# Group-normalized self-attention on image tokens with fused output projection and residual

A Trainium2 kernel in raw Bass, and a series of changes to it. Each change is traced through the code, then its result is given.

The kernel normalizes eight 64-channel images in groups of two channels, runs 256-token attention per image, and adds the gamma-scaled projection to the input. Batches sit in pairs across 128 partitions; DVE, PE and Pool form the group statistics, and DVE and ACT write the normalized `H`. PE projects four copies of queries and keys, which ACT and DVE split into high and low parts, and it folds value and output weights into `WU` so that `U` already carries the projection. Per batch, PE writes scores to one of four `bank_s` banks, DVE takes row maxima, ACT exponentiates, DVE and Pool normalize into `A`, and PE transposes through `bank_t` and multiplies by `U` into `bank_o` or `bank_u`. Every engine runs its own instruction list, and counting semaphores with explicit thresholds order the sharing of buffers and banks between engines.

## The reference

~~~python
import numpy as np
import jax
import jax.numpy as jnp
def _softmax(x, axis=-1):
    return jax.nn.softmax(x, axis=axis)
def _gelu(x):
    return jax.nn.gelu(x, approximate=True)
def _silu(x):
    return jax.nn.silu(x)
def _sigmoid(x):
    return jax.nn.sigmoid(x)
def _layernorm(x, axis=-1, eps=1e-05):
    m = jnp.mean(x, axis=axis, keepdims=True)
    v = jnp.var(x, axis=axis, keepdims=True)
    return (x - m) / jnp.sqrt(v + eps)
def _scatter_add(tgt, idx, src, axis=0):
    return tgt.at[idx].add(src)
def _segment_sum(src, seg, n):
    return jax.ops.segment_sum(src, seg, n)
kernel_name = 'mk_conv_seq_d1_conv_nchw256_r4_248427'
def setup_inputs(seed: int=0):
    np.random.seed(seed)
    _w = jnp.asarray
    def _rec_inputs():
        import jax
        import jax.numpy as jnp
        _gk = jax.random.key(seed)
        x = 7.22e-05 + 1 * jax.random.normal(jax.random.fold_in(_gk, 1), (8, 64, 16, 16), jnp.float32)
        return x
    x = _rec_inputs()
    def _L0_conv_setup():
        import jax, jax.numpy as jnp
        import numpy as np
        EPS = 1e-05
        GROUPS = 32
        def group_norm(x, w, b):
            B, C, H, W = x.shape
            g = GROUPS
            xr = x.reshape(B, g, C // g, H * W)
            mean = xr.mean(axis=(2, 3), keepdims=True)
            var = xr.var(axis=(2, 3), keepdims=True)
            h = ((xr - mean) / jnp.sqrt(var + EPS)).reshape(B, C, H, W)
            return h * w[None, :, None, None] + b[None, :, None, None]
        key = jax.random.key(seed)
        ks = jax.random.split(key, 7)
        B, C, H, W = (8, 64, 16, 16)
        d = C // 8
        x = jax.random.normal(ks[0], (B, C, H, W), dtype=jnp.float32)
        norm_w = 1.0 + 0.1 * jax.random.normal(ks[1], (C,), dtype=jnp.float32)
        norm_b = 0.1 * jax.random.normal(ks[2], (C,), dtype=jnp.float32)
        s = 1.0 / np.sqrt(C)
        Wq = jax.random.normal(ks[3], (d, C), dtype=jnp.float32) * s
        Wk = jax.random.normal(ks[4], (d, C), dtype=jnp.float32) * s
        Wv = jax.random.normal(ks[5], (C, C), dtype=jnp.float32) * s
        Wproj = jax.random.normal(ks[6], (C, C), dtype=jnp.float32) * s
        gamma = jnp.full((1,), 0.5, dtype=jnp.float32)
        return {'x': x, 'norm_w': norm_w, 'norm_b': norm_b, 'Wq': Wq, 'Wk': Wk, 'Wv': Wv, 'Wproj': Wproj, 'gamma': gamma}
    _L0_conv_all = _L0_conv_setup()
    _L0_conv_in = {k: v for k, v in _L0_conv_all.items() if k in ('norm_w', 'norm_b', 'Wq', 'Wk', 'Wv', 'Wproj', 'gamma')}
    del _L0_conv_all
    return {'x': x, 'L0_conv_norm_w': _L0_conv_in['norm_w'], 'L0_conv_norm_b': _L0_conv_in['norm_b'], 'L0_conv_Wq': _L0_conv_in['Wq'], 'L0_conv_Wk': _L0_conv_in['Wk'], 'L0_conv_Wv': _L0_conv_in['Wv'], 'L0_conv_Wproj': _L0_conv_in['Wproj'], 'L0_conv_gamma': _L0_conv_in['gamma']}
def reference(x, L0_conv_norm_w, L0_conv_norm_b, L0_conv_Wq, L0_conv_Wk, L0_conv_Wv, L0_conv_Wproj, L0_conv_gamma):
    import jax
    import jax.numpy as jnp
    def _L0_conv_ref(x, norm_w, norm_b, Wq, Wk, Wv, Wproj, gamma):
        import jax, jax.numpy as jnp
        import numpy as np
        EPS = 1e-05
        GROUPS = 32
        def group_norm(x, w, b):
            B, C, H, W = x.shape
            g = GROUPS
            xr = x.reshape(B, g, C // g, H * W)
            mean = xr.mean(axis=(2, 3), keepdims=True)
            var = xr.var(axis=(2, 3), keepdims=True)
            h = ((xr - mean) / jnp.sqrt(var + EPS)).reshape(B, C, H, W)
            return h * w[None, :, None, None] + b[None, :, None, None]
        B, C, H, W = x.shape
        N = H * W
        h = group_norm(x, norm_w, norm_b)
        hf = h.reshape(B, C, N)
        d = Wq.shape[0]
        q = jnp.einsum('dc,bcn->bnd', Wq, hf)
        k = jnp.einsum('dc,bcn->bdn', Wk, hf)
        v = jnp.einsum('oc,bcn->bno', Wv, hf)
        scale = d ** (-0.5)
        attn = jax.nn.softmax(jnp.einsum('bnd,bdm->bnm', q, k) * scale, axis=-1)
        out = jnp.einsum('bnm,bmo->bno', attn, v)
        out = out.transpose(0, 2, 1).reshape(B, C, H, W)
        proj = jnp.einsum('oc,bchw->bohw', Wproj, out)
        return x + gamma[0] * proj
    def _gn(v, G=32, eps=1e-05):
        B_, C_, H_, W_ = v.shape
        g = v.reshape(B_, G, C_ // G, H_, W_)
        m = jnp.mean(g, axis=(2, 3, 4), keepdims=True)
        s = jnp.var(g, axis=(2, 3, 4), keepdims=True)
        return ((g - m) / jnp.sqrt(s + eps)).reshape(v.shape)
    def _ln_c(v, eps=1e-06):
        m = jnp.mean(v, axis=1, keepdims=True)
        s = jnp.var(v, axis=1, keepdims=True)
        return (v - m) / jnp.sqrt(s + eps)
    def _ln_t(v, eps=1e-05):
        m = jnp.mean(v, axis=-1, keepdims=True)
        s = jnp.var(v, axis=-1, keepdims=True)
        return (v - m) / jnp.sqrt(s + eps)
    def _to_tokens(v):
        B_, C_, H_, W_ = v.shape
        return v.reshape(B_, C_, H_ * W_).transpose(0, 2, 1)
    def _from_tokens(t, like):
        B_, C_, H_, W_ = like.shape
        return t.transpose(0, 2, 1).reshape(B_, C_, H_, W_)
    x = _L0_conv_ref(x, L0_conv_norm_w, L0_conv_norm_b, L0_conv_Wq, L0_conv_Wk, L0_conv_Wv, L0_conv_Wproj, L0_conv_gamma)
    return x
_drawn_inputs = setup_inputs
def setup_inputs(seed=0):
    import zlib
    import numpy as np
    out = dict(_drawn_inputs(seed))
    spreads = {}
    factors = {'L0_conv_norm_w': 2.878}
    for name, (base, spread) in spreads.items():
        noise = np.random.default_rng([zlib.crc32(name.encode()), seed]).standard_normal(out[name].shape)
        drawn = base * np.exp(spread * noise) if base else spread * noise
        out[name] = jnp.asarray(drawn.astype(out[name].dtype))
    for name, factor in factors.items():
        out[name] = (out[name] * factor).astype(out[name].dtype)
    return out
~~~

## The kernel

This version passes the check below.

~~~python
from contextlib import ExitStack
import concourse.bass as bass
from concourse import mybir
ALU = mybir.AluOpType
ACT = mybir.ActivationFunctionType
AX_X = mybir.AxisListType.X
F32 = mybir.dt.float32
F32R = mybir.dt.float32r
BF16 = mybir.dt.bfloat16
B, C, HH, WW = 8, 64, 16, 16
N = HH * WW
GROUPS = 32
CPG = C // GROUPS
D = C // 8
EPS = 1e-5
SCALE = float(D) ** -0.5
P = 128
PAIRS = B // 2
QUADS = B // 4
PARTS = 4
ROWS = PARTS * D
NH = N // P
NORM_W, NORM_B, GAMMA, QMASK, KMASK = range(5)
WQ = KMASK + 1
WK = WQ + 2 * ROWS
WV = WK + 2 * ROWS
WPROJ = WV + P
PACK_COLS = WPROJ + P
WARM = (3968, 640, 1536, 512, 1024)
def build_attention(nc, x, pack, out):
    x_pairs = x.rearrange("(j s) c n -> j (s c) n", s=2)
    out_pairs = out.rearrange("(j s) c n -> j (s c) n", s=2)
    with ExitStack() as ctx:
        def sb(name, shape, dt=F32):
            return ctx.enter_context(nc.sbuf_tensor(name, shape, dt))
        def bank(name):
            return ctx.enter_context(nc.psum_tensor(name, [P, 512], F32))
        def sem(name):
            return ctx.enter_context(nc.semaphore(name))
        X = sb("X", [P, PAIRS, N])
        par = sb("par", [P, PACK_COLS])
        zeros = sb("zeros", [P, 512], BF16)
        neg_half_g = sb("neg_half_g", [P, P])
        ident = sb("ident", [P, P])
        exponent = sb("exponent", [P, 2])
        warm_exp = sb("warm_exp", [P, 1])
        stats = sb("stats", [P, PAIRS, 6])
        mv = sb("mv", [P, PAIRS, 2])
        dev = sb("dev", [P, PAIRS])
        dev2 = sb("dev2", [P, PAIRS])
        var = sb("var", [P, PAIRS])
        negm_w = sb("negm_w", [P, PAIRS])
        rstd = sb("rstd", [P, PAIRS])
        mul = sb("mul", [P, PAIRS])
        add = sb("add", [P, PAIRS])
        H = sb("H", [P, PAIRS, N])
        WU = sb("WU", [P, P])
        QKhi = sb("QKhi", [P, QUADS, 2 * N], F32R)
        Qs = sb("Qs", [P, QUADS, N], F32R)
        Ks = sb("Ks", [P, QUADS, N], F32R)
        WQS = sb("WQS", [P, 2 * ROWS])
        U = sb("U", [P, PAIRS, NH, P])
        negmax = sb("negmax", [P, B, NH])
        den = sb("den", [P, B, NH])
        rec = sb("rec", [P, B, NH])
        E = sb("E", [P, B, NH, N])
        A = sb("A", [P, B, NH, N])
        AT = sb("AT", [P, B, NH, N])
        Y = sb("Y", [P, PAIRS, N])
        bank_t = [bank("t0"), bank("t1")]
        bank_q, bank_k = bank_t
        bank_s = [bank(f"s{i}") for i in range(4)]
        bank_u = bank("bank_u")
        bank_o = bank("bank_o")
        bank_gn = [bank_s[3], bank_s[2]]
        bank_m = bank_o
        last = PAIRS - 1
        outputs = [(p, slice(0, N), (bank_o, bank_u)[p % 2]) for p in range(last)]
        outputs += [(last, slice(0, P), bank_u), (last, slice(P, N), bank_o)]
        x_in = [sem(f"x_in{j}") for j in range(PAIRS)]
        par_in = sem("par_in")
        zeros_set, neg_g_set, ident_set = sem("zeros_set"), sem("neg_g_set"), sem("ident_set")
        exponent_set, wq_scaled, pool_chain = sem("exponent_set"), sem("wq_scaled"), sem("pool_chain")
        stats_done, mv_done, group_stats = sem("stats_done"), sem("mv_done"), sem("group_stats")
        dev_done, dev2_done, var_done, negm_w_done = sem("dev_done"), sem("dev2_done"), sem("var_done"), sem("negm_w_done")
        rstd_done, mul_done, add_done = sem("rstd_done"), sem("mul_done"), sem("add_done")
        h_dve, h_act = sem("h_dve"), sem("h_act")
        wu_ready, wu_kept = sem("wu_ready"), sem("wu_kept")
        qk_ready, qk_high, qk_stacked = sem("qk_ready"), sem("qk_high"), sem("qk_stacked")
        u_ready, u_kept = sem("u_ready"), sem("u_kept")
        s_ready, max_done, exp_done = sem("s_ready"), sem("max_done"), sem("exp_done")
        rec_done, normed_even, normed_odd = sem("rec_done"), sem("normed_even"), sem("normed_odd")
        turned, at_even, at_odd = sem("turned"), sem("at_even"), sem("at_odd")
        pv_ready = sem("pv_ready")
        y_done, y_out = sem("y_done"), sem("y_out")
        block = ctx.enter_context(nc.Block())
        @block.sync
        def _(sp):
            for j in (0, 2):
                sp.dma_start(X[:, j, :], x_pairs[j]).then_inc(x_in[j], 16)
            for j in range(last):
                sp.wait_ge(y_done, j + 1)
                sp.dma_start(out_pairs[j], Y[:, j, :]).then_inc(y_out, 16)
            for h in range(NH):
                tokens = slice(h * P, (h + 1) * P)
                sp.wait_ge(y_done, PAIRS + h)
                sp.dma_start(out_pairs[last][:, tokens], Y[:, last, tokens]).then_inc(y_out, 16)
            sp.wait_ge(y_out, 16 * (last + NH))
        @block.gpsimd
        def _(pool):
            nc.gpsimd.memset(ident[:], 0.0).then_inc(pool_chain, 1)
            nc.gpsimd.memset(neg_half_g[:], -1.0 / CPG).then_inc(pool_chain, 1)
            pool.wait_ge(pool_chain, 1)
            nc.gpsimd.affine_select(out=ident[:], in_=ident[:], compare_op=ALU.not_equal, fill=1.0, base=0,
                                    pattern=[[-1, P]], channel_multiplier=1).then_inc(ident_set, 1)
            blocks = neg_half_g[:].rearrange("p (g c) -> p g c", c=CPG)
            pool.wait_ge(pool_chain, 2)
            nc.gpsimd.affine_select(out=blocks, in_=blocks, compare_op=ALU.is_ge, fill=0.0, base=0,
                                    pattern=[[-CPG, P // CPG], [0, CPG]], channel_multiplier=1).then_inc(pool_chain, 1)
            pool.wait_ge(pool_chain, 3)
            nc.gpsimd.affine_select(out=blocks, in_=blocks, compare_op=ALU.is_ge, fill=0.0, base=CPG - 1,
                                    pattern=[[CPG, P // CPG], [0, CPG]], channel_multiplier=-1).then_inc(neg_g_set, 1)
            nc.gpsimd.memset(exponent[:], -0.5).then_inc(exponent_set, 1)
            pool.wait_ge(par_in, 16)
            nc.gpsimd.tensor_scalar(WQS[:], par[:, WQ:WQ + 2 * ROWS], SCALE, None, ALU.mult).then_inc(wq_scaled, 1)
            pool.wait_ge(exponent_set, 1)
            for q in range(QUADS):
                two = slice(2 * q, 2 * q + 2)
                pool.wait_ge(var_done, q + 1)
                nc.gpsimd.tensor_tensor(rstd[:, two], var[:, two], exponent[:], ALU.pow).then_inc(rstd_done, 1)
            for b in range(1, B, 2):
                pool.wait_ge(rec_done, b + 1)
                for h in range(NH):
                    nc.gpsimd.tensor_scalar(A[:, b, h, :], E[:, b, h, :], rec[:, b, h:h + 1], None,
                                            ALU.mult).then_inc(normed_odd, 1)
        @block.scalar
        def _(act):
            for j in (1, 3):
                act.dma_start(X[:, j, :], x_pairs[j]).then_inc(x_in[j], 16)
            act.dma_start(par[:], pack).then_inc(par_in, 16)
            act.wait_ge(zeros_set, 1)
            nc.scalar.activation(warm_exp[:], zeros[:, 0:1], ACT.Exp)
            def keep_high(q):
                for t, src in enumerate((bank_q, bank_k)):
                    act.wait_ge(qk_ready, 2 * q + t + 1)
                    nc.scalar.copy(QKhi[:, q, t * N:(t + 1) * N], src[:, 0:N]).then_inc(qk_high, 1)
            def norm_odd(q):
                j = 2 * q + 1
                act.wait_ge(mul_done, q + 1)
                act.wait_ge(add_done, 2 * q + 1)
                act.wait_ge(x_in[j], 16)
                nc.scalar.activation(H[:, j, :], X[:, j, :], ACT.Identity, bias=add[:, j:j + 1],
                                     scale=mul[:, j:j + 1]).then_inc(h_act, 1)
            def keep_u(q):
                act.wait_ge(u_ready, q + 1)
                nc.scalar.copy(U[:, 2 * q:2 * q + 2, :, :].rearrange("p j h c -> p (j h c)"), bank_u[:]).then_inc(u_kept, 1)
            def exps(b):
                act.wait_ge(max_done, b + 1)
                for h in range(NH):
                    nc.scalar.activation(E[:, b, h, :], bank_s[b % 4][:, h * N:(h + 1) * N], ACT.Exp,
                                         bias=negmax[:, b, h:h + 1], accum_out=den[:, b, h:h + 1]).then_inc(exp_done, 1)
            def keep_turned(b):
                act.wait_ge(turned, b + 1)
                nc.scalar.copy(AT[:, b, :, :].rearrange("p m n -> p (m n)"),
                               bank_t[b % 2][:]).then_inc((at_even, at_odd)[b % 2], 1)
            def keep_wu():
                act.wait_ge(wu_ready, 1)
                nc.scalar.activation(WU[:], bank_m[:, 0:P], ACT.Copy,
                                     scale=par[:, GAMMA:GAMMA + 1]).then_inc(wu_kept, 1)
            norm_odd(0)
            keep_wu()
            norm_odd(1)
            keep_high(0)
            keep_u(0)
            keep_high(1)
            keep_u(1)
            exps(0)
            exps(1)
            for b in range(2, B):
                exps(b)
                keep_turned(b - 2)
            keep_turned(B - 2)
        @block.vector
        def _(dve):
            nc.vector.memset(zeros[:], 0.0).then_inc(zeros_set, 1)
            def channel_stats(q):
                for j in (2 * q, 2 * q + 1):
                    dve.wait_ge(x_in[j], 16)
                    nc.vector.bn_stats(stats[:, j, :], X[:, j, :]).then_inc(stats_done, 1)
                for j in (2 * q, 2 * q + 1):
                    dve.wait_ge(stats_done, j + 1)
                    nc.vector.bn_aggr(mv[:, j, :], stats[:, j, :]).then_inc(mv_done, 1)
            def group_var(q):
                two = slice(2 * q, 2 * q + 2)
                dve.wait_ge(group_stats, q + 1)
                neg = bank_gn[q][:, 0:4].rearrange("p (j t) -> p t j", t=2)
                nc.vector.tensor_tensor(dev[:, two], neg[:, 0, :], mv[:, two, 0], ALU.add).then_inc(dev_done, 1)
                dve.wait_ge(dev_done, q + 1)
                nc.vector.tensor_tensor(dev2[:, two], dev[:, two], dev[:, two], ALU.mult).then_inc(dev2_done, 1)
                dve.wait_ge(dev2_done, q + 1)
                nc.vector.scalar_tensor_tensor(out=var[:, two], in0=dev2[:, two], scalar=EPS, in1=neg[:, 1, :],
                                               op0=ALU.add, op1=ALU.subtract).then_inc(var_done, 1)
                if q == 0:
                    dve.wait_ge(par_in, 16)
                nc.vector.tensor_scalar(negm_w[:, two], neg[:, 0, :], par[:, NORM_W:NORM_W + 1], None,
                                        ALU.mult).then_inc(negm_w_done, 1)
            def affine(q):
                j = 2 * q
                dve.wait_ge(rstd_done, q + 1)
                nc.vector.tensor_scalar(mul[:, j:j + 2], rstd[:, j:j + 2], par[:, NORM_W:NORM_W + 1], None,
                                        ALU.mult).then_inc(mul_done, 1)
                dve.wait_ge(negm_w_done, q + 1)
                for i in (1, 0):
                    nc.vector.tensor_scalar(add[:, j + i:j + i + 1], negm_w[:, j + i:j + i + 1],
                                            rstd[:, j + i:j + i + 1], par[:, NORM_B:NORM_B + 1], ALU.mult,
                                            ALU.add).then_inc(add_done, 1)
                dve.wait_ge(mul_done, q + 1)
                dve.wait_ge(add_done, 2 * q + 2)
                nc.vector.tensor_scalar(H[:, j, :], X[:, j, :], mul[:, j:j + 1], add[:, j:j + 1], ALU.mult,
                                        ALU.add).then_inc(h_dve, 1)
            def stack(q):
                for t, (dst, src, mask) in enumerate(((Qs, bank_q, QMASK), (Ks, bank_k, KMASK))):
                    dve.wait_ge(qk_high, 2 * q + t + 1)
                    nc.vector.scalar_tensor_tensor(out=dst[:, q, :], in0=QKhi[:, q, t * N:(t + 1) * N].bitcast(F32),
                                                   scalar=par[:, mask:mask + 1], in1=src[:, 0:N],
                                                   op0=ALU.mult, op1=ALU.add).then_inc(qk_stacked, 1)
            def row_max(b):
                dve.wait_ge(s_ready, b + 1)
                nc.vector.tensor_reduce(negmax[:, b, :], bank_s[b % 4][:].rearrange("p (h m) -> p h m", h=NH),
                                        AX_X, ALU.max, negate=True).then_inc(max_done, 1)
            def reciprocal(b):
                dve.wait_ge(exp_done, NH * (b + 1))
                nc.vector.reciprocal(rec[:, b, :], den[:, b, :]).then_inc(rec_done, 1)
            def normalize(b):
                dve.wait_ge(rec_done, b + 1)
                for h in range(NH):
                    nc.vector.tensor_scalar(A[:, b, h, :], E[:, b, h, :], rec[:, b, h:h + 1], None,
                                            ALU.mult).then_inc(normed_even, 1)
            def keep_turned(b):
                dve.wait_ge(turned, b + 1)
                nc.vector.tensor_copy(AT[:, b, :, :].rearrange("p m n -> p (m n)"), bank_t[b % 2][:]).then_inc(at_odd, 1)
            def residual(n):
                p, tokens, bank = outputs[n]
                dve.wait_ge(pv_ready, n + 1)
                nc.vector.tensor_tensor(Y[:, p, tokens], bank[:, tokens], X[:, p, tokens],
                                        ALU.add).then_inc(y_done, 1)
            channel_stats(0)
            channel_stats(1)
            group_var(0)
            group_var(1)
            affine(0)
            affine(1)
            stack(0)
            for p in range(PAIRS):
                row_max(2 * p)
                row_max(2 * p + 1)
                if p == 0:
                    stack(1)
                if p >= 2:
                    residual(p - 2)
                reciprocal(2 * p)
                normalize(2 * p)
                reciprocal(2 * p + 1)
            residual(last - 1)
            keep_turned(B - 1)
            for h in range(NH):
                residual(last + h)
        @block.tensor
        def _(pe):
            pe.wait_ge(zeros_set, 1)
            def keep_warm(stage, bank):
                left = WARM[stage]
                while left > 0:
                    n = min(left, 512)
                    nc.tensor.matmul(bank[:, 0:n], zeros[:, 0:P], zeros[:, 0:n], start=True, stop=True)
                    left -= n
            def weights_u():
                pe.wait_ge(par_in, 16)
                nc.tensor.matmul(bank_m[:, 0:P], par[:, WV:WV + P], par[:, WPROJ:WPROJ + P], start=True,
                                 stop=True).then_inc(wu_ready, 1)
            def group_stats_of(q):
                if q == 0:
                    pe.wait_ge(neg_g_set, 1)
                pe.wait_ge(mv_done, 2 * q + 2)
                nc.tensor.matmul(bank_gn[q][:, 0:4], neg_half_g[:],
                                 mv[:, 2 * q:2 * q + 2, :].rearrange("p j t -> p (j t)"), start=True,
                                 stop=True).then_inc(group_stats, 1)
            def project_qk(q):
                if q == 0:
                    pe.wait_ge(wq_scaled, 1)
                pe.wait_ge(h_dve, q + 1)
                pe.wait_ge(h_act, q + 1)
                if q >= 1:
                    pe.wait_ge(qk_stacked, 2 * q)
                for dst, w in ((bank_q, WQS[:]), (bank_k, par[:, WK:WK + 2 * ROWS])):
                    for i, j in enumerate((2 * q, 2 * q + 1)):
                        mm = nc.tensor.matmul(dst[2 * ROWS * i:2 * ROWS * (i + 1), 0:N], w, H[:, j, :], start=True, stop=True)
                    mm.then_inc(qk_ready, 1)
            def project_u(q):
                if q == 0:
                    pe.wait_ge(wu_kept, 1)
                else:
                    pe.wait_ge(u_kept, q)
                for i, j in enumerate((2 * q, 2 * q + 1)):
                    for h in range(NH):
                        k = (i * NH + h) * P
                        mm = nc.tensor.matmul(bank_u[:, k:k + P], H[:, j, h * P:(h + 1) * P], WU[:], start=True,
                                              stop=True)
                mm.then_inc(u_ready, 1)
            def scores_by_query(p):
                if p % 2 == 0:
                    pe.wait_ge(qk_stacked, p + 2)
                for b in (2 * p, 2 * p + 1):
                    if p >= 2:
                        pe.wait_ge(exp_done, NH * (b - 3))
                    r = ROWS * (b % 4)
                    for h in range(NH):
                        mm = nc.tensor.matmul(bank_s[b % 4][:, h * N:(h + 1) * N],
                                              Qs[r:r + ROWS, b // 4, h * P:(h + 1) * P], Ks[r:r + ROWS, b // 4, :],
                                              start=True, stop=True)
                    mm.then_inc(s_ready, 1)
            def turn_attention(b):
                if b == 0:
                    pe.wait_ge(ident_set, 1)
                    pe.wait_ge(qk_stacked, 2 * QUADS)
                if b >= 2:
                    pe.wait_ge((at_even, at_odd)[b % 2], b // 2)
                for h in range(NH):
                    pe.wait_ge((normed_even, normed_odd)[b % 2], NH * (b // 2) + h + 1)
                    for m in range(NH):
                        mm = nc.tensor.transpose(bank_t[b % 2][:, m * N + h * P:m * N + (h + 1) * P],
                                                 A[:, b, h, m * P:(m + 1) * P], ident[:])
                mm.then_inc(turned, 1)
            def weigh_values(n):
                p, tokens, bank = outputs[n]
                pe.wait_ge(at_even, p + 1)
                pe.wait_ge(at_odd, p + 1)
                if p % 2 == 0:
                    pe.wait_ge(u_kept, p // 2 + 1)
                if n == 0:
                    pe.wait_ge(wu_kept, 1)
                if n == 1:
                    pe.wait_ge(u_kept, QUADS)
                if n >= 2:
                    pe.wait_ge(y_done, n - 1)
                for m in range(NH):
                    for i in range(2):
                        mm = nc.tensor.matmul(bank[i * C:(i + 1) * C, tokens], U[:, p, m, i * C:(i + 1) * C],
                                              AT[:, 2 * p + i, m, tokens], start=(m == 0), stop=(m == NH - 1))
                mm.then_inc(pv_ready, 1)
            keep_warm(0, bank_s[0])
            group_stats_of(0)
            keep_warm(1, bank_s[0])
            group_stats_of(1)
            keep_warm(2, bank_s[0])
            weights_u()
            project_qk(0)
            project_u(0)
            keep_warm(3, bank_s[0])
            scores_by_query(0)
            project_qk(1)
            project_u(1)
            scores_by_query(1)
            for p in range(last):
                turn_attention(2 * p)
                turn_attention(2 * p + 1)
                if p + 2 < PAIRS:
                    scores_by_query(p + 2)
                weigh_values(p)
            turn_attention(2 * last)
            turn_attention(2 * last + 1)
            for h in range(NH):
                weigh_values(last + h)
def pack_parameters(norm_w, norm_b, Wq, Wk, Wv, Wproj, gamma, np):
    pack = np.zeros((P, PACK_COLS), np.float32)
    part = (np.arange(P) % ROWS) // D
    pack[:, QMASK] = np.where(part >= 2, -1.0, 0.0)
    pack[:, KMASK] = np.where(part % 2 == 1, -1.0, 0.0)
    for s in range(2):
        rows = slice(s * C, (s + 1) * C)
        pack[rows, NORM_W], pack[rows, NORM_B] = norm_w, norm_b
        for part in range(PARTS):
            k = s * ROWS + part * D
            pack[rows, WQ + k:WQ + k + D] = Wq.T
            pack[rows, WK + k:WK + k + D] = Wk.T
        pack[rows, WV + s * C:WV + (s + 1) * C] = Wv
        pack[rows, WPROJ + s * C:WPROJ + (s + 1) * C] = Wproj.T
    pack[:, GAMMA] = gamma[0]
    return pack
def kernel(x, L0_conv_norm_w, L0_conv_norm_b, L0_conv_Wq, L0_conv_Wk, L0_conv_Wv, L0_conv_Wproj, L0_conv_gamma):
    import numpy as np
    import concourse.bacc as bacc
    from concourse.bass_utils import run_bass_kernel_spmd
    x = np.ascontiguousarray(x).reshape(B, C, N)
    pack = pack_parameters(*(np.asarray(v) for v in (L0_conv_norm_w, L0_conv_norm_b, L0_conv_Wq, L0_conv_Wk,
                                                      L0_conv_Wv, L0_conv_Wproj, L0_conv_gamma)), np)
    nc = bacc.Bacc("TRN2", target_bir_lowering=False, num_devices=1)
    arrays = {"x_dram": x, "pack_dram": pack}
    args = [nc.dram_tensor(name, v.shape, F32, kind="ExternalInput").ap() for name, v in arrays.items()]
    out = nc.dram_tensor("out_dram", (B, C, N), F32, kind="ExternalOutput").ap()
    build_attention(nc, *args, out)
    got = run_bass_kernel_spmd(nc, [arrays], core_ids=[0])
    return got.results[0]["out_dram"].reshape(B, C, HH, WW)
~~~

## The check

Each version is built for the chip and then run in the instruction-level simulator with its race detector on. The run must end, and the outputs must be finite and agree with the reference within bounds. A version can fail by a data race (a PSUM bank conflict among them), a semaphore race, a deadlock, NaN or inf, wrong values, a read of memory that it has not written, or a refusal by the build. The simulator fills memory that was never written with NaN and refuses most reads of bytes that still belong to an earlier tile.

## Change 1, to the kernel above

~~~diff
--- before.py
+++ after.py
@@ -251,16 +251,16 @@
             affine(0)
             affine(1)
             stack(0)
-            for p in range(PAIRS):
-                row_max(2 * p)
-                row_max(2 * p + 1)
-                if p == 0:
-                    stack(1)
-                if p >= 2:
-                    residual(p - 2)
-                reciprocal(2 * p)
-                normalize(2 * p)
-                reciprocal(2 * p + 1)
+            row_max(0)
+            row_max(1)
+            stack(1)
+            for b in range(B):
+                reciprocal(b)
+                if b + 2 < B:
+                    row_max(b + 2)
+                normalize(b)
+                if b % 2 == 1 and b >= 5:
+                    residual(b // 2 - 2)
             residual(last - 1)
             keep_turned(B - 1)
             for h in range(NH):
~~~

The DVE loop now runs per batch, calling `reciprocal(b)` and `normalize(b)` for every `b` and `row_max(b + 2)` where `b + 2 < B`, while the Pool loop and the PE waits stay as printed. Two things are to be checked: whether each `A[:, b, h, :]` is written by one engine before its transposes read it, and whether the `normed_even` count in `turn_attention` is reached only after that batch's own `normalize`.

On DVE, `for b in range(B):` calls `normalize(b)` for all eight batches, and each call writes `A[:, b, h, :]` for h = 0 and 1 after `dve.wait_ge(rec_done, b + 1)`. On Pool, `for b in range(1, B, 2):` writes the same slices for b = 1, 3, 5, 7 after `pool.wait_ge(rec_done, b + 1)`. For b = 1 both waits name `rec_done` 2, which `reciprocal(1)` supplies ahead of both writes. Nothing after that point orders the two, so `A[:, 1, 0, :]` has two unordered writers: a race. They store the same product, so this overlap alone need not change a value.

The count is a second fault, and it does endanger values. Every `normalize` adds 2 to `normed_even`, so batch 1 brings it to 4. `turn_attention(2)` waits for 3 and 4, and may therefore transpose `A[:, 2, h, :]` before `normalize(2)` writes it. The double write is met first, because `turn_attention(1)` precedes `turn_attention(2)` on PE and waits for `normed_odd` 1, which Pool's write of batch 1 carries.

Verdict: it fails with a data race.

Result: the version failed with a data race.

~~~text
RaceCondition: Single-core race (core 0)
WRITE(A) without proper synchronization with prior op WRITE(A) which is DVE instruction #38, but this WRITE is only synchronized with DVE instructions through #36.
Prior Instruction I-238 : DVE TensorScalarPtr wait:S[rec_done]>=2 out=[dt.float32@A_set+512:[[4096, 128], [1, 256]]] in=[dt.float32@E_set+512:[[4096, 128], [1, 256]], dt.float32@rec_set+2:[[16, 128], [1, 1]]] op0=AluOpType.mult reverse0=False op1=AluOpType.bypass reverse1=False apply_transpose=False is_tensor_scalar_addr=False is_scalar_tensor_tensor=False is_tensor_tensor_scan=False negate_second_output=False  update:S[normed_even]++1
[cut]
~~~

## Change 2, to the kernel above

This one passes the check and is taken as given; some later changes start from it.

~~~diff
--- before.py
+++ after.py
@@ -89,7 +89,7 @@
         qk_ready, qk_high, qk_stacked = sem("qk_ready"), sem("qk_high"), sem("qk_stacked")
         u_ready, u_kept = sem("u_ready"), sem("u_kept")
         s_ready, max_done, exp_done = sem("s_ready"), sem("max_done"), sem("exp_done")
-        rec_done, normed_even, normed_odd = sem("rec_done"), sem("normed_even"), sem("normed_odd")
+        rec_done, normed = sem("rec_done"), sem("normed")
         turned, at_even, at_odd = sem("turned"), sem("at_even"), sem("at_odd")
         pv_ready = sem("pv_ready")
         y_done, y_out = sem("y_done"), sem("y_out")
@@ -128,11 +128,6 @@
                 two = slice(2 * q, 2 * q + 2)
                 pool.wait_ge(var_done, q + 1)
                 nc.gpsimd.tensor_tensor(rstd[:, two], var[:, two], exponent[:], ALU.pow).then_inc(rstd_done, 1)
-            for b in range(1, B, 2):
-                pool.wait_ge(rec_done, b + 1)
-                for h in range(NH):
-                    nc.gpsimd.tensor_scalar(A[:, b, h, :], E[:, b, h, :], rec[:, b, h:h + 1], None,
-                                            ALU.mult).then_inc(normed_odd, 1)
         @block.scalar
         def _(act):
             for j in (1, 3):
@@ -140,10 +135,9 @@
             act.dma_start(par[:], pack).then_inc(par_in, 16)
             act.wait_ge(zeros_set, 1)
             nc.scalar.activation(warm_exp[:], zeros[:, 0:1], ACT.Exp)
-            def keep_high(q):
-                for t, src in enumerate((bank_q, bank_k)):
-                    act.wait_ge(qk_ready, 2 * q + t + 1)
-                    nc.scalar.copy(QKhi[:, q, t * N:(t + 1) * N], src[:, 0:N]).then_inc(qk_high, 1)
+            def keep_high(q, t):
+                act.wait_ge(qk_ready, 2 * q + t + 1)
+                nc.scalar.copy(QKhi[:, q, t * N:(t + 1) * N], (bank_q, bank_k)[t][:, 0:N]).then_inc(qk_high, 1)
             def norm_odd(q):
                 j = 2 * q + 1
                 act.wait_ge(mul_done, q + 1)
@@ -170,12 +164,14 @@
             norm_odd(0)
             keep_wu()
             norm_odd(1)
-            keep_high(0)
+            keep_high(0, 0)
+            keep_high(0, 1)
             keep_u(0)
-            keep_high(1)
+            keep_high(1, 0)
+            exps(0)
+            keep_high(1, 1)
+            exps(1)
             keep_u(1)
-            exps(0)
-            exps(1)
             for b in range(2, B):
                 exps(b)
                 keep_turned(b - 2)
@@ -235,7 +231,7 @@
                 dve.wait_ge(rec_done, b + 1)
                 for h in range(NH):
                     nc.vector.tensor_scalar(A[:, b, h, :], E[:, b, h, :], rec[:, b, h:h + 1], None,
-                                            ALU.mult).then_inc(normed_even, 1)
+                                            ALU.mult).then_inc(normed, 1)
             def keep_turned(b):
                 dve.wait_ge(turned, b + 1)
                 nc.vector.tensor_copy(AT[:, b, :, :].rearrange("p m n -> p (m n)"), bank_t[b % 2][:]).then_inc(at_odd, 1)
@@ -251,16 +247,16 @@
             affine(0)
             affine(1)
             stack(0)
-            for p in range(PAIRS):
-                row_max(2 * p)
-                row_max(2 * p + 1)
-                if p == 0:
-                    stack(1)
-                if p >= 2:
-                    residual(p - 2)
-                reciprocal(2 * p)
-                normalize(2 * p)
-                reciprocal(2 * p + 1)
+            row_max(0)
+            row_max(1)
+            stack(1)
+            for b in range(B):
+                reciprocal(b)
+                if b + 2 < B:
+                    row_max(b + 2)
+                normalize(b)
+                if b % 2 == 1 and b >= 5:
+                    residual(b // 2 - 2)
             residual(last - 1)
             keep_turned(B - 1)
             for h in range(NH):
@@ -326,7 +322,7 @@
                 if b >= 2:
                     pe.wait_ge((at_even, at_odd)[b % 2], b // 2)
                 for h in range(NH):
-                    pe.wait_ge((normed_even, normed_odd)[b % 2], NH * (b // 2) + h + 1)
+                    pe.wait_ge(normed, NH * b + h + 1)
                     for m in range(NH):
                         mm = nc.tensor.transpose(bank_t[b % 2][:, m * N + h * P:m * N + (h + 1) * P],
                                                  A[:, b, h, m * P:(m + 1) * P], ident[:])
@@ -361,14 +357,13 @@
             project_qk(1)
             project_u(1)
             scores_by_query(1)
-            for p in range(last):
-                turn_attention(2 * p)
-                turn_attention(2 * p + 1)
+            for p in range(PAIRS):
                 if p + 2 < PAIRS:
                     scores_by_query(p + 2)
-                weigh_values(p)
-            turn_attention(2 * last)
-            turn_attention(2 * last + 1)
+                turn_attention(2 * p)
+                if p >= 1:
+                    weigh_values(p - 1)
+                turn_attention(2 * p + 1)
             for h in range(NH):
                 weigh_values(last + h)
 def pack_parameters(norm_w, norm_b, Wq, Wk, Wv, Wproj, gamma, np):
~~~

## Change 3, on top of change 2

~~~diff
--- before.py
+++ after.py
@@ -141,7 +141,7 @@
             def norm_odd(q):
                 j = 2 * q + 1
                 act.wait_ge(mul_done, q + 1)
-                act.wait_ge(add_done, 2 * q + 1)
+                act.wait_ge(add_done, (1, 4)[q])
                 act.wait_ge(x_in[j], 16)
                 nc.scalar.activation(H[:, j, :], X[:, j, :], ACT.Identity, bias=add[:, j:j + 1],
                                      scale=mul[:, j:j + 1]).then_inc(h_act, 1)
~~~

The `add_done` threshold in `norm_odd` becomes 1 for the first quad and 4 for the second. Two things are to be checked: whether each threshold is reached only after the `add` column that `norm_odd` reads has been written, and whether `affine(1)` can bring `add_done` to 4 without waiting on anything that follows `norm_odd(1)`.

`affine(q)` writes its columns under `for i in (1, 0):`, one `add_done` per instruction. `affine(0)`, with j = 0, writes column 1 for count 1 and column 0 for count 2. `affine(1)`, with j = 2, writes column 3 for count 3 and column 2 for count 4. All four come from DVE, whose queue is strict FIFO. `norm_odd(0)` reads `add[:, 1:2]` at count 1, and `norm_odd(1)` reads `add[:, 3:4]` at count 4, one past the count that column 3 carries. `mul_done` at q + 1 covers `mul`, since one instruction writes both columns of a quad.

To reach 4, `affine(1)` needs `rstd_done` 2 and `negm_w_done` 2. Pool's `rstd` needs `var_done` 2 from `group_var(1)`, which needs `group_stats` 2, which PE gives after `mv_done` 4 from `channel_stats(1)`. The loads issued by ACT stand ahead of `norm_odd(0)`. DVE first waits for ACT's arithmetic in `stack(0)`, through `qk_high`, and `stack(0)` follows `affine(1)`. So nothing that feeds count 4 sits behind `norm_odd(1)`.

Verdict: it passes the check.

Result: the version passed the check.

## Change 4, on top of change 2

This one passes the check and is taken as given; some later changes start from it.

~~~diff
--- before.py
+++ after.py
@@ -26,7 +26,8 @@
 WV = WK + 2 * ROWS
 WPROJ = WV + P
 PACK_COLS = WPROJ + P
-WARM = (3968, 640, 1536, 512, 1024)
+ADD_ORDER = ((1, 0), (0, 1))
+WARM = (3500, 640, 1536, 256, 1024)
 def build_attention(nc, x, pack, out):
     x_pairs = x.rearrange("(j s) c n -> j (s c) n", s=2)
     out_pairs = out.rearrange("(j s) c n -> j (s c) n", s=2)
~~~

## Change 5, on top of change 4

~~~diff
--- before.py
+++ after.py
@@ -85,7 +85,7 @@
         stats_done, mv_done, group_stats = sem("stats_done"), sem("mv_done"), sem("group_stats")
         dev_done, dev2_done, var_done, negm_w_done = sem("dev_done"), sem("dev2_done"), sem("var_done"), sem("negm_w_done")
         rstd_done, mul_done, add_done = sem("rstd_done"), sem("mul_done"), sem("add_done")
-        h_dve, h_act = sem("h_dve"), sem("h_act")
+        h_even, h_act = sem("h_even"), sem("h_act")
         wu_ready, wu_kept = sem("wu_ready"), sem("wu_kept")
         qk_ready, qk_high, qk_stacked = sem("qk_ready"), sem("qk_high"), sem("qk_stacked")
         u_ready, u_kept = sem("u_ready"), sem("u_kept")
@@ -129,6 +129,10 @@
                 two = slice(2 * q, 2 * q + 2)
                 pool.wait_ge(var_done, q + 1)
                 nc.gpsimd.tensor_tensor(rstd[:, two], var[:, two], exponent[:], ALU.pow).then_inc(rstd_done, 1)
+            pool.wait_ge(mul_done, 2)
+            pool.wait_ge(add_done, 3)
+            nc.gpsimd.tensor_scalar(H[:, 2, :], X[:, 2, :], mul[:, 2:3], add[:, 2:3], ALU.mult,
+                                    ALU.add).then_inc(h_even, 1)
         @block.scalar
         def _(act):
             for j in (1, 3):
@@ -180,20 +184,22 @@
         @block.vector
         def _(dve):
             nc.vector.memset(zeros[:], 0.0).then_inc(zeros_set, 1)
-            def channel_stats(q):
-                for j in (2 * q, 2 * q + 1):
-                    dve.wait_ge(x_in[j], 16)
-                    nc.vector.bn_stats(stats[:, j, :], X[:, j, :]).then_inc(stats_done, 1)
-                for j in (2 * q, 2 * q + 1):
-                    dve.wait_ge(stats_done, j + 1)
-                    nc.vector.bn_aggr(mv[:, j, :], stats[:, j, :]).then_inc(mv_done, 1)
-            def group_var(q):
-                two = slice(2 * q, 2 * q + 2)
+            def channel_stats(j):
+                dve.wait_ge(x_in[j], 16)
+                nc.vector.bn_stats(stats[:, j, :], X[:, j, :]).then_inc(stats_done, 1)
+            def channel_mean_var(j):
+                dve.wait_ge(stats_done, j + 1)
+                nc.vector.bn_aggr(mv[:, j, :], stats[:, j, :]).then_inc(mv_done, 1)
+            def of_quad(q):
+                return slice(2 * q, 2 * q + 2), bank_gn[q][:, 0:4].rearrange("p (j t) -> p t j", t=2)
+            def group_deviation(q):
+                two, neg = of_quad(q)
                 dve.wait_ge(group_stats, q + 1)
-                neg = bank_gn[q][:, 0:4].rearrange("p (j t) -> p t j", t=2)
                 nc.vector.tensor_tensor(dev[:, two], neg[:, 0, :], mv[:, two, 0], ALU.add).then_inc(dev_done, 1)
                 dve.wait_ge(dev_done, q + 1)
                 nc.vector.tensor_tensor(dev2[:, two], dev[:, two], dev[:, two], ALU.mult).then_inc(dev2_done, 1)
+            def group_var(q):
+                two, neg = of_quad(q)
                 dve.wait_ge(dev2_done, q + 1)
                 nc.vector.scalar_tensor_tensor(out=var[:, two], in0=dev2[:, two], scalar=EPS, in1=neg[:, 1, :],
                                                op0=ALU.add, op1=ALU.subtract).then_inc(var_done, 1)
@@ -207,14 +213,15 @@
                 nc.vector.tensor_scalar(mul[:, j:j + 2], rstd[:, j:j + 2], par[:, NORM_W:NORM_W + 1], None,
                                         ALU.mult).then_inc(mul_done, 1)
                 dve.wait_ge(negm_w_done, q + 1)
-                for i in (1, 0):
+                for i in ADD_ORDER[q]:
                     nc.vector.tensor_scalar(add[:, j + i:j + i + 1], negm_w[:, j + i:j + i + 1],
                                             rstd[:, j + i:j + i + 1], par[:, NORM_B:NORM_B + 1], ALU.mult,
                                             ALU.add).then_inc(add_done, 1)
-                dve.wait_ge(mul_done, q + 1)
-                dve.wait_ge(add_done, 2 * q + 2)
-                nc.vector.tensor_scalar(H[:, j, :], X[:, j, :], mul[:, j:j + 1], add[:, j:j + 1], ALU.mult,
-                                        ALU.add).then_inc(h_dve, 1)
+            def norm_first():
+                dve.wait_ge(mul_done, 1)
+                dve.wait_ge(add_done, 2)
+                nc.vector.tensor_scalar(H[:, 0, :], X[:, 0, :], mul[:, 0:1], add[:, 0:1], ALU.mult,
+                                        ALU.add).then_inc(h_even, 1)
             def stack(q):
                 for t, (dst, src, mask) in enumerate(((Qs, bank_q, QMASK), (Ks, bank_k, KMASK))):
                     dve.wait_ge(qk_high, 2 * q + t + 1)
@@ -243,9 +250,18 @@
                                         ALU.add).then_inc(y_done, 1)
             channel_stats(0)
             channel_stats(1)
+            channel_mean_var(0)
+            channel_mean_var(1)
+            channel_stats(2)
+            group_deviation(0)
             group_var(0)
+            channel_stats(3)
+            channel_mean_var(2)
+            channel_mean_var(3)
+            affine(0)
+            group_deviation(1)
+            norm_first()
             group_var(1)
-            affine(0)
             affine(1)
             stack(0)
             row_max(0)
@@ -285,7 +301,7 @@
             def project_qk(q):
                 if q == 0:
                     pe.wait_ge(wq_scaled, 1)
-                pe.wait_ge(h_dve, q + 1)
+                pe.wait_ge(h_even, q + 1)
                 pe.wait_ge(h_act, q + 1)
                 if q >= 1:
                     pe.wait_ge(qk_stacked, 2 * q)
~~~

Normalization of `H[:, 2, :]` moves to Pool, the DVE statistics steps are interleaved across quads, and `affine` takes its column order from `ADD_ORDER`. Two things are to be checked: whether each `add_done` threshold, in `norm_odd` and on Pool, implies that the `add` column read there is written, and whether `h_even`, incremented by two engines, reaches each count in the order `project_qk` assumes.

`norm_odd` waits for `add_done` at `2 * q + 1`, that is 1 and 3. `affine(0)` follows `ADD_ORDER[0]`, `(1, 0)`: column 1 carries count 1 and column 0 carries count 2. `norm_odd(0)` reads column 1 at 1, and `norm_first` reads column 0 at 2; both are written. `affine(1)` follows `(0, 1)` with j = 2: column 2 carries count 3 and column 3 carries count 4. Pool's wait for 3 covers `add[:, 2:3]`.

`norm_odd(1)` has j = 3 and reads `add[:, 3:4]` as its bias once `add_done` is 3. The DVE write of that column is the instruction that carries count 4. ACT's other waits, `mul_done` 2 and `x_in[3]` 16, are satisfied ahead of that write. The read and the write are unordered, a data race on `add`, and ACT may form `H[:, 3, :]` from a bias not yet stored, on a chip too.

`h_even` itself holds: `norm_first` gives 1, and Pool adds the second count only after `add_done` 3 from `affine(1)`, later on DVE's strict FIFO queue.

Verdict: it fails with a data race.

Result: the version failed with a data race.

~~~text
RaceCondition: Single-core race (core 0)
READ(add) without proper synchronization with prior op WRITE(add) which is DVE instruction #24, but this READ is only synchronized with DVE instructions through #23.
Prior Instruction I-201 : DVE TensorScalarPtr out=[dt.float32@add_set+3:[[4, 128], [1, 1]]] in=[dt.float32@negm_w_set+3:[[4, 128], [1, 1]], dt.float32@rstd_set+3:[[4, 128], [1, 1]], dt.float32@par_set+1:[[389, 128], [1, 1]]] op0=AluOpType.mult reverse0=False op1=AluOpType.add reverse1=False apply_transpose=False is_tensor_scalar_addr=False is_scalar_tensor_tensor=False is_tensor_tensor_scan=False negate_second_output=False  update:S[add_done]++1
[cut]
~~~

## Change 6, to the kernel above

~~~diff
--- before.py
+++ after.py
@@ -72,11 +72,10 @@
         bank_s = [bank(f"s{i}") for i in range(4)]
         bank_u = bank("bank_u")
         bank_o = bank("bank_o")
+        bank_pv = [bank_o, bank_u]
         bank_gn = [bank_s[3], bank_s[2]]
         bank_m = bank_o
         last = PAIRS - 1
-        outputs = [(p, slice(0, N), (bank_o, bank_u)[p % 2]) for p in range(last)]
-        outputs += [(last, slice(0, P), bank_u), (last, slice(P, N), bank_o)]
         x_in = [sem(f"x_in{j}") for j in range(PAIRS)]
         par_in = sem("par_in")
         zeros_set, neg_g_set, ident_set = sem("zeros_set"), sem("neg_g_set"), sem("ident_set")
@@ -239,10 +238,9 @@
             def keep_turned(b):
                 dve.wait_ge(turned, b + 1)
                 nc.vector.tensor_copy(AT[:, b, :, :].rearrange("p m n -> p (m n)"), bank_t[b % 2][:]).then_inc(at_odd, 1)
-            def residual(n):
-                p, tokens, bank = outputs[n]
-                dve.wait_ge(pv_ready, n + 1)
-                nc.vector.tensor_tensor(Y[:, p, tokens], bank[:, tokens], X[:, p, tokens],
+            def residual(p, tokens, n):
+                dve.wait_ge(pv_ready, n)
+                nc.vector.tensor_tensor(Y[:, p, tokens], bank_pv[p % 2][:, tokens], X[:, p, tokens],
                                         ALU.add).then_inc(y_done, 1)
             channel_stats(0)
             channel_stats(1)
@@ -257,14 +255,14 @@
                 if p == 0:
                     stack(1)
                 if p >= 2:
-                    residual(p - 2)
+                    residual(p - 2, slice(0, N), p - 1)
                 reciprocal(2 * p)
                 normalize(2 * p)
                 reciprocal(2 * p + 1)
-            residual(last - 1)
+            residual(last - 1, slice(0, N), last)
             keep_turned(B - 1)
             for h in range(NH):
-                residual(last + h)
+                residual(last, slice(h * P, (h + 1) * P), PAIRS + h)
         @block.tensor
         def _(pe):
             pe.wait_ge(zeros_set, 1)
@@ -331,21 +329,20 @@
                         mm = nc.tensor.transpose(bank_t[b % 2][:, m * N + h * P:m * N + (h + 1) * P],
                                                  A[:, b, h, m * P:(m + 1) * P], ident[:])
                 mm.then_inc(turned, 1)
-            def weigh_values(n):
-                p, tokens, bank = outputs[n]
+            def weigh_values(p, tokens):
                 pe.wait_ge(at_even, p + 1)
                 pe.wait_ge(at_odd, p + 1)
                 if p % 2 == 0:
                     pe.wait_ge(u_kept, p // 2 + 1)
-                if n == 0:
+                if p == 0:
                     pe.wait_ge(wu_kept, 1)
-                if n == 1:
+                if p == 1:
                     pe.wait_ge(u_kept, QUADS)
-                if n >= 2:
-                    pe.wait_ge(y_done, n - 1)
+                if p >= 2:
+                    pe.wait_ge(y_done, p - 1)
                 for m in range(NH):
                     for i in range(2):
-                        mm = nc.tensor.matmul(bank[i * C:(i + 1) * C, tokens], U[:, p, m, i * C:(i + 1) * C],
+                        mm = nc.tensor.matmul(bank_pv[p % 2][i * C:(i + 1) * C, tokens], U[:, p, m, i * C:(i + 1) * C],
                                               AT[:, 2 * p + i, m, tokens], start=(m == 0), stop=(m == NH - 1))
                 mm.then_inc(pv_ready, 1)
             keep_warm(0, bank_s[0])
@@ -366,11 +363,11 @@
                 turn_attention(2 * p + 1)
                 if p + 2 < PAIRS:
                     scores_by_query(p + 2)
-                weigh_values(p)
+                weigh_values(p, slice(0, N))
             turn_attention(2 * last)
             turn_attention(2 * last + 1)
             for h in range(NH):
-                weigh_values(last + h)
+                weigh_values(last, slice(h * P, (h + 1) * P))
 def pack_parameters(norm_w, norm_b, Wq, Wk, Wv, Wproj, gamma, np):
     pack = np.zeros((P, PACK_COLS), np.float32)
     part = (np.arange(P) % ROWS) // D
~~~

The `outputs` table goes away; each pair's output bank becomes `bank_pv[p % 2]`, so both token halves of the last pair use `bank_u`. Two things are to be checked: whether the `y_done` wait of `p - 1` covers every earlier reader of the bank being written, and whether the second half's matmuls are kept apart from the `residual` read of the first half in `bank_u`.

`y_done` rises by one per `residual`. Pair 2 writes `bank_pv[0]`, that is `bank_o`, after `y_done` 1, when pair 0's residual has read it. Pair 3 writes `bank_u` after `y_done` 2, when pair 1's residual has read it. For pairs 0 and 1, `wu_kept` 1 and `u_kept` 2 cover ACT's reads of these banks. The wait covers the readers of earlier pairs.

For pair 3, `weigh_values` runs twice, both times into `bank_u` and with the same waits: `at_even` 4, `at_odd` 4, `y_done` 2. The first call writes columns 0 to 127 and gives `pv_ready` 4. The second finds its waits met and goes straight on to columns 128 to 255. DVE's residual for h = 0 waits for `pv_ready` 4 and reads `bank_u[:, 0:128]` on all 128 partitions, while PE writes partitions 0 to 63 and 64 to 127. The Trainium skill, page "PSUM — Partial Sum Buffer", states that two engines in one bank and quadrant at once collide, disjoint columns included, and that such a read returns wrong data. Nothing separates these accesses, so they race on the chip too.

Verdict: it fails with a data race.

Result: the version failed with a data race.

~~~text
PsumBankConflict: PSUM bank conflict (core 0): DVE READ(bank_u) and the earlier PE WRITE(bank_u) both use PSUM bank 6, partitions 0-31, and nothing orders them: the earlier instruction is PE instruction #100 and engine DVE is only synchronized with PE instructions through #97. Two engines may not access one 2048-byte PSUM bank within the same 32-partition quadrant at the same time, reads included and whether or not their bytes overlap (here partitions 0-63 on PE and 0-127 on DVE): the bank is one single-ported RAM per partition and the hardware does not arbitrate. On trn2 the NEFF runs to completion and NRT reports TRAINIUM_NC_ERROR_TYPE_PSUM_COLLISION (NRT_EXEC_COMPLETED_WITH_ERR, code 1004), a colliding read can return corrupted data and a colliding Activation or DVE write is mostly dropped; measured for every pairing of a PE write, an Activation read or write and a DVE read or write in one block, clean across quadrants and across banks. Order the two with a semaphore wait, or put them on different banks. (neuron-cc's scheduler fences such pairs, in a pass concourse does not run; Tile serializes the accesses to each PSUM bank.)
[cut]
~~~

## Change 7, on top of change 4

~~~diff
--- before.py
+++ after.py
@@ -85,7 +85,7 @@
         stats_done, mv_done, group_stats = sem("stats_done"), sem("mv_done"), sem("group_stats")
         dev_done, dev2_done, var_done, negm_w_done = sem("dev_done"), sem("dev2_done"), sem("var_done"), sem("negm_w_done")
         rstd_done, mul_done, add_done = sem("rstd_done"), sem("mul_done"), sem("add_done")
-        h_dve, h_act = sem("h_dve"), sem("h_act")
+        h_even, h_act = sem("h_even"), sem("h_act")
         wu_ready, wu_kept = sem("wu_ready"), sem("wu_kept")
         qk_ready, qk_high, qk_stacked = sem("qk_ready"), sem("qk_high"), sem("qk_stacked")
         u_ready, u_kept = sem("u_ready"), sem("u_kept")
@@ -129,6 +129,10 @@
                 two = slice(2 * q, 2 * q + 2)
                 pool.wait_ge(var_done, q + 1)
                 nc.gpsimd.tensor_tensor(rstd[:, two], var[:, two], exponent[:], ALU.pow).then_inc(rstd_done, 1)
+            pool.wait_ge(mul_done, 2)
+            pool.wait_ge(add_done, 3)
+            nc.gpsimd.tensor_scalar(H[:, 2, :], X[:, 2, :], mul[:, 2:3], add[:, 2:3], ALU.mult,
+                                    ALU.add).then_inc(h_even, 1)
         @block.scalar
         def _(act):
             for j in (1, 3):
@@ -142,7 +146,7 @@
             def norm_odd(q):
                 j = 2 * q + 1
                 act.wait_ge(mul_done, q + 1)
-                act.wait_ge(add_done, 2 * q + 1)
+                act.wait_ge(add_done, (1, 4)[q])
                 act.wait_ge(x_in[j], 16)
                 nc.scalar.activation(H[:, j, :], X[:, j, :], ACT.Identity, bias=add[:, j:j + 1],
                                      scale=mul[:, j:j + 1]).then_inc(h_act, 1)
@@ -180,20 +184,22 @@
         @block.vector
         def _(dve):
             nc.vector.memset(zeros[:], 0.0).then_inc(zeros_set, 1)
-            def channel_stats(q):
-                for j in (2 * q, 2 * q + 1):
-                    dve.wait_ge(x_in[j], 16)
-                    nc.vector.bn_stats(stats[:, j, :], X[:, j, :]).then_inc(stats_done, 1)
-                for j in (2 * q, 2 * q + 1):
-                    dve.wait_ge(stats_done, j + 1)
-                    nc.vector.bn_aggr(mv[:, j, :], stats[:, j, :]).then_inc(mv_done, 1)
-            def group_var(q):
-                two = slice(2 * q, 2 * q + 2)
+            def channel_stats(j):
+                dve.wait_ge(x_in[j], 16)
+                nc.vector.bn_stats(stats[:, j, :], X[:, j, :]).then_inc(stats_done, 1)
+            def channel_mean_var(j):
+                dve.wait_ge(stats_done, j + 1)
+                nc.vector.bn_aggr(mv[:, j, :], stats[:, j, :]).then_inc(mv_done, 1)
+            def of_quad(q):
+                return slice(2 * q, 2 * q + 2), bank_gn[q][:, 0:4].rearrange("p (j t) -> p t j", t=2)
+            def group_deviation(q):
+                two, neg = of_quad(q)
                 dve.wait_ge(group_stats, q + 1)
-                neg = bank_gn[q][:, 0:4].rearrange("p (j t) -> p t j", t=2)
                 nc.vector.tensor_tensor(dev[:, two], neg[:, 0, :], mv[:, two, 0], ALU.add).then_inc(dev_done, 1)
                 dve.wait_ge(dev_done, q + 1)
                 nc.vector.tensor_tensor(dev2[:, two], dev[:, two], dev[:, two], ALU.mult).then_inc(dev2_done, 1)
+            def group_var(q):
+                two, neg = of_quad(q)
                 dve.wait_ge(dev2_done, q + 1)
                 nc.vector.scalar_tensor_tensor(out=var[:, two], in0=dev2[:, two], scalar=EPS, in1=neg[:, 1, :],
                                                op0=ALU.add, op1=ALU.subtract).then_inc(var_done, 1)
@@ -207,14 +213,15 @@
                 nc.vector.tensor_scalar(mul[:, j:j + 2], rstd[:, j:j + 2], par[:, NORM_W:NORM_W + 1], None,
                                         ALU.mult).then_inc(mul_done, 1)
                 dve.wait_ge(negm_w_done, q + 1)
-                for i in (1, 0):
+                for i in ADD_ORDER[q]:
                     nc.vector.tensor_scalar(add[:, j + i:j + i + 1], negm_w[:, j + i:j + i + 1],
                                             rstd[:, j + i:j + i + 1], par[:, NORM_B:NORM_B + 1], ALU.mult,
                                             ALU.add).then_inc(add_done, 1)
-                dve.wait_ge(mul_done, q + 1)
-                dve.wait_ge(add_done, 2 * q + 2)
-                nc.vector.tensor_scalar(H[:, j, :], X[:, j, :], mul[:, j:j + 1], add[:, j:j + 1], ALU.mult,
-                                        ALU.add).then_inc(h_dve, 1)
+            def norm_first():
+                dve.wait_ge(mul_done, 1)
+                dve.wait_ge(add_done, 2)
+                nc.vector.tensor_scalar(H[:, 0, :], X[:, 0, :], mul[:, 0:1], add[:, 0:1], ALU.mult,
+                                        ALU.add).then_inc(h_even, 1)
             def stack(q):
                 for t, (dst, src, mask) in enumerate(((Qs, bank_q, QMASK), (Ks, bank_k, KMASK))):
                     dve.wait_ge(qk_high, 2 * q + t + 1)
@@ -243,9 +250,18 @@
                                         ALU.add).then_inc(y_done, 1)
             channel_stats(0)
             channel_stats(1)
+            channel_mean_var(0)
+            channel_mean_var(1)
+            channel_stats(2)
+            group_deviation(0)
             group_var(0)
+            channel_stats(3)
+            channel_mean_var(2)
+            channel_mean_var(3)
+            affine(0)
+            group_deviation(1)
+            norm_first()
             group_var(1)
-            affine(0)
             affine(1)
             stack(0)
             row_max(0)
@@ -285,7 +301,7 @@
             def project_qk(q):
                 if q == 0:
                     pe.wait_ge(wq_scaled, 1)
-                pe.wait_ge(h_dve, q + 1)
+                pe.wait_ge(h_even, q + 1)
                 pe.wait_ge(h_act, q + 1)
                 if q >= 1:
                     pe.wait_ge(qk_stacked, 2 * q)
~~~

Pool now normalizes `H[:, 2, :]`, DVE statistics are interleaved across quads, `affine` follows `ADD_ORDER`, and `norm_odd` waits for `add_done` at 1 and 4. Two things are to be checked: whether every `add_done` threshold guarantees the `add` column its waiter reads, and whether `h_even`, shared by DVE and Pool, lets `project_qk` start only after the needed `H` rows are written.

`affine(0)` uses `ADD_ORDER[0]`, `(1, 0)`: `add` column 1 carries count 1 and column 0 carries count 2. `affine(1)` uses `(0, 1)`: column 2 carries 3 and column 3 carries 4. The readers match one by one: `norm_odd(0)` reads column 1 at 1, `norm_first` column 0 at 2, Pool column 2 at 3, and `norm_odd(1)` column 3 at 4. `mul_done` 1 and 2 each cover both `mul` columns of a quad. Pool's `X[:, 2, :]` is loaded, because DVE waited for `x_in[2]` in `channel_stats(2)`, well before count 3.

`norm_first` adds one to `h_even`, and Pool adds one after `mul_done` 2 and `add_done` 3. Both of those come from `affine(1)`, behind `norm_first` on DVE. The Trainium skill, page "PSUM — Partial Sum Buffer", states that VectorE's queue is strict FIFO, and `group_var(1)` and the wait for Pool's `rstd_done` 2 stand between the two. So `h_even` 1 means `H[:, 0, :]` and 2 adds `H[:, 2, :]`, while `h_act` 1 and 2 cover `H[:, 1, :]` and `H[:, 3, :]`. Pool's new wait follows both `rstd` instructions, so `affine(1)` has its `rstd_done` 2 and no cycle forms.

Verdict: it passes the check.

Result: the version passed the check.

## Change 8, on top of change 4

~~~diff
--- before.py
+++ after.py
@@ -85,7 +85,7 @@
         stats_done, mv_done, group_stats = sem("stats_done"), sem("mv_done"), sem("group_stats")
         dev_done, dev2_done, var_done, negm_w_done = sem("dev_done"), sem("dev2_done"), sem("var_done"), sem("negm_w_done")
         rstd_done, mul_done, add_done = sem("rstd_done"), sem("mul_done"), sem("add_done")
-        h_dve, h_act = sem("h_dve"), sem("h_act")
+        h_even, h_act = sem("h_even"), sem("h_act")
         wu_ready, wu_kept = sem("wu_ready"), sem("wu_kept")
         qk_ready, qk_high, qk_stacked = sem("qk_ready"), sem("qk_high"), sem("qk_stacked")
         u_ready, u_kept = sem("u_ready"), sem("u_kept")
@@ -129,6 +129,10 @@
                 two = slice(2 * q, 2 * q + 2)
                 pool.wait_ge(var_done, q + 1)
                 nc.gpsimd.tensor_tensor(rstd[:, two], var[:, two], exponent[:], ALU.pow).then_inc(rstd_done, 1)
+            pool.wait_ge(mul_done, 2)
+            pool.wait_ge(add_done, 3)
+            nc.gpsimd.tensor_scalar(H[:, 2, :], X[:, 2, :], mul[:, 2:3], add[:, 2:3], ALU.mult,
+                                    ALU.add).then_inc(h_even, 1)
         @block.scalar
         def _(act):
             for j in (1, 3):
@@ -142,7 +146,7 @@
             def norm_odd(q):
                 j = 2 * q + 1
                 act.wait_ge(mul_done, q + 1)
-                act.wait_ge(add_done, 2 * q + 1)
+                act.wait_ge(add_done, (1, 4)[q])
                 act.wait_ge(x_in[j], 16)
                 nc.scalar.activation(H[:, j, :], X[:, j, :], ACT.Identity, bias=add[:, j:j + 1],
                                      scale=mul[:, j:j + 1]).then_inc(h_act, 1)
@@ -180,20 +184,22 @@
         @block.vector
         def _(dve):
             nc.vector.memset(zeros[:], 0.0).then_inc(zeros_set, 1)
-            def channel_stats(q):
-                for j in (2 * q, 2 * q + 1):
-                    dve.wait_ge(x_in[j], 16)
-                    nc.vector.bn_stats(stats[:, j, :], X[:, j, :]).then_inc(stats_done, 1)
-                for j in (2 * q, 2 * q + 1):
-                    dve.wait_ge(stats_done, j + 1)
-                    nc.vector.bn_aggr(mv[:, j, :], stats[:, j, :]).then_inc(mv_done, 1)
-            def group_var(q):
-                two = slice(2 * q, 2 * q + 2)
+            def channel_stats(j):
+                dve.wait_ge(x_in[j], 16)
+                nc.vector.bn_stats(stats[:, j, :], X[:, j, :]).then_inc(stats_done, 1)
+            def channel_mean_var(j):
+                dve.wait_ge(stats_done, j + 1)
+                nc.vector.bn_aggr(mv[:, j, :], stats[:, j, :]).then_inc(mv_done, 1)
+            def of_quad(q):
+                return slice(2 * q, 2 * q + 2), bank_gn[q][:, 0:4].rearrange("p (j t) -> p t j", t=2)
+            def group_deviation(q):
+                two, neg = of_quad(q)
                 dve.wait_ge(group_stats, q + 1)
-                neg = bank_gn[q][:, 0:4].rearrange("p (j t) -> p t j", t=2)
                 nc.vector.tensor_tensor(dev[:, two], neg[:, 0, :], mv[:, two, 0], ALU.add).then_inc(dev_done, 1)
                 dve.wait_ge(dev_done, q + 1)
                 nc.vector.tensor_tensor(dev2[:, two], dev[:, two], dev[:, two], ALU.mult).then_inc(dev2_done, 1)
+            def group_var(q):
+                two, neg = of_quad(q)
                 dve.wait_ge(dev2_done, q + 1)
                 nc.vector.scalar_tensor_tensor(out=var[:, two], in0=dev2[:, two], scalar=EPS, in1=neg[:, 1, :],
                                                op0=ALU.add, op1=ALU.subtract).then_inc(var_done, 1)
@@ -211,10 +217,11 @@
                     nc.vector.tensor_scalar(add[:, j + i:j + i + 1], negm_w[:, j + i:j + i + 1],
                                             rstd[:, j + i:j + i + 1], par[:, NORM_B:NORM_B + 1], ALU.mult,
                                             ALU.add).then_inc(add_done, 1)
-                dve.wait_ge(mul_done, q + 1)
-                dve.wait_ge(add_done, 2 * q + 2)
-                nc.vector.tensor_scalar(H[:, j, :], X[:, j, :], mul[:, j:j + 1], add[:, j:j + 1], ALU.mult,
-                                        ALU.add).then_inc(h_dve, 1)
+            def norm_first():
+                dve.wait_ge(mul_done, 1)
+                dve.wait_ge(add_done, 2)
+                nc.vector.tensor_scalar(H[:, 0, :], X[:, 0, :], mul[:, 0:1], add[:, 0:1], ALU.mult,
+                                        ALU.add).then_inc(h_even, 1)
             def stack(q):
                 for t, (dst, src, mask) in enumerate(((Qs, bank_q, QMASK), (Ks, bank_k, KMASK))):
                     dve.wait_ge(qk_high, 2 * q + t + 1)
@@ -243,9 +250,18 @@
                                         ALU.add).then_inc(y_done, 1)
             channel_stats(0)
             channel_stats(1)
+            channel_mean_var(0)
+            channel_mean_var(1)
+            channel_stats(2)
+            group_deviation(0)
             group_var(0)
+            channel_stats(3)
+            channel_mean_var(2)
+            channel_mean_var(3)
+            affine(0)
+            group_deviation(1)
+            norm_first()
             group_var(1)
-            affine(0)
             affine(1)
             stack(0)
             row_max(0)
@@ -285,7 +301,7 @@
             def project_qk(q):
                 if q == 0:
                     pe.wait_ge(wq_scaled, 1)
-                pe.wait_ge(h_dve, q + 1)
+                pe.wait_ge(h_even, q + 1)
                 pe.wait_ge(h_act, q + 1)
                 if q >= 1:
                     pe.wait_ge(qk_stacked, 2 * q)
~~~

Pool now normalizes `H[:, 2, :]` after `add_done` reaches 3, DVE statistics are interleaved, `norm_odd` waits for 1 and 4, and `affine` keeps its `(1, 0)` order. Two things are to be checked: whether the interleaved `group_deviation`, `group_var` and `affine` calls can all obtain their waited counts, and whether `add_done` at 3 means that `add[:, 2:3]` is written.

`channel_mean_var(0)` and `channel_mean_var(1)` bring `mv_done` to 2, so PE gives `group_stats` 1, and `group_deviation(0)` and `group_var(0)` run. `var_done` 1 lets Pool give `rstd_done` 1 to `affine(0)`. `channel_mean_var(2)` and `channel_mean_var(3)`, ahead of `affine(0)`, bring `mv_done` to 4, so `group_deviation(1)` gets `group_stats` 2. `norm_first` needs `mul_done` 1 and `add_done` 2, both from `affine(0)`. `group_var(1)` gives `var_done` 2, and Pool answers with `rstd_done` 2 for `affine(1)`. Every count comes from earlier work, and this place holds.

`affine(1)` has j = 2 and `for i in (1, 0):`, so column 3 of `add` is written first, carrying count 3, and column 2 second, carrying count 4. `norm_odd(1)` reads column 3 at 4, which is safe. Pool passes `pool.wait_ge(add_done, 3)` and reads `add[:, 2:3]`, whose write is the DVE instruction that carries 4. `mul_done` 2 was given ahead of both `add` writes and orders neither. Pool's read races with DVE's write, and `H[:, 2, :]` may be built from an unwritten bias, on a chip too.

Verdict: it fails with a data race.

Result: the version failed with a data race.

~~~text
RaceCondition: Single-core race (core 0)
READ(add) without proper synchronization with prior op WRITE(add) which is DVE instruction #24, but this READ is only synchronized with DVE instructions through #23.
Prior Instruction I-201 : DVE TensorScalarPtr out=[dt.float32@add_set+2:[[4, 128], [1, 1]]] in=[dt.float32@negm_w_set+2:[[4, 128], [1, 1]], dt.float32@rstd_set+2:[[4, 128], [1, 1]], dt.float32@par_set+1:[[389, 128], [1, 1]]] op0=AluOpType.mult reverse0=False op1=AluOpType.add reverse1=False apply_transpose=False is_tensor_scalar_addr=False is_scalar_tensor_tensor=False is_tensor_tensor_scan=False negate_second_output=False  update:S[add_done]++1
[cut]
~~~
